# A change to a kernel

A Trainium2 kernel in raw Bass. Each change is traced through the code before it is run; then its result is given, and at the end why.

## The inputs

From the reference program:

~~~python
kernel_name = 'mk_adaln_ffn_d1_seqx_r8_534d3f'
~~~

The reference program's inputs, by name, type and shape:

~~~text
x: float32 [128, 32, 512]
cond_512: float32 [128, 64]
L0_cond_weights: float32 [4, 32, 32, 3]
L0_cond_biases: float32 [4, 32]
L0_cond_mod_w: float32 [4, 32, 64]
L0_cond_mod_b: float32 [4, 32]
L0_ffn_gate_w: float32 [16, 512]
L0_ffn_bias: float32 [16]
L0_ffn_Wg: float32 [16, 256, 512]
L0_ffn_Wu: float32 [16, 256, 512]
L0_ffn_Wd: float32 [16, 512, 256]
L0_ffn_Sg: float32 [256, 512]
L0_ffn_Su: float32 [256, 512]
L0_ffn_Sd: float32 [512, 256]
~~~

## The kernel

This version passes the check below. Parts that the changes do not touch are left out, as marked.

~~~python
from contextlib import ExitStack
import concourse.bass as bass
from concourse import mybir
P = 128
F32 = mybir.dt.float32
F32R = mybir.dt.float32r
BF16 = mybir.dt.bfloat16
I32 = mybir.dt.int32
U32 = mybir.dt.uint32
ALU = mybir.AluOpType
ACT = mybir.ActivationFunctionType
AX_X = mybir.AxisListType.X
def mk_adaln_ffn(nc, x, style, cw, cb, mod_w, mod_b, gate_w, ebias, Wg, Wu, Wd, Sg, Su, Sd, out):
    B, C, L = x.shape
    NL, _, _, K = cw.shape
    SD = style.shape[1]
    E, I, H = Wg.shape
    TOPK = 4
    T = B * C
    G = T // P
    NB = P // C
    HC = H // P
    IC = I // P
    JOB = 2 * P
    MAXJOBS = T // JOB
    assert 2 * MAXJOBS == T // P
    COLS = T // P
    PAD = 2 * P
    TAPS = (3, 6, 3, 6)
    TAP0 = (0, 3, 9, 12)
    NT = sum(TAPS)
    UP, SAME, DOWN, SQ = K, K + 1, K + 3, K + 7
    NM = K + 7
    Q = P // C
    W = 2 * L // Q
    SCALE = 1.0 / float(C * K * K) ** 0.5
    assert L == 512 and H == L and C * NB == P and 2 * I == 512 and NL == 4 and K == 3
    JOBS = TOPK * T // JOB + E
    WBANK = (2, 3, 6, 7, 0, 1)
    SHARED_WBANK = (2, 3, 6, 7, 4, 5)
    BK = (1 / 8, 3 / 8, 3 / 8, 1 / 8)
    UPK = tuple(2 * b for b in BK)
    x_rows = x.rearrange("b c l -> (b c) l")
    h_rows = nc.dram_tensor("h_rows", [T + PAD, H], F32, kind="Internal").ap()
    lists = nc.dram_tensor("lists", [P * E * COLS, 2], F32, kind="Internal").ap()
    with ExitStack() as ctx:
        def sb(name, shape, dt=F32):
            return ctx.enter_context(nc.sbuf_tensor(name, shape, dt))
        def sem(name):
            return ctx.enter_context(nc.semaphore(name))
        bank = [ctx.enter_context(nc.psum_tensor(f"bank{i}", [P, 512], F32)) for i in range(8)]
# ... lines 52 to 87 left out
        wraw = sb("wraw", [P, 2 * IC, H])
        wdraw = sb("wdraw", [P, HC, I])
# ... lines 90 to 128 left out
        cnt = sb("cnt", [P, E])
        over = sb("over", [P, E, E])
        njobs = sb("njobs", [P, E])
        before = sb("before", [P, E + 1, E])
# ... lines 133 to 141 left out
        table = sb("table", [P, E + 1, 5], I32)
# ... lines 143 to 162 left out
        S = {n: sem(n) for n in names}
        LANDS = {nc.gpsimd.engine: "pool", nc.scalar.engine: "act", nc.vector.engine: "dve", nc.tensor.engine: "pe"}
        def land(eng):
            eng.sem_inc(S[f"landed_{LANDS[eng.engine]}"], 1)
        def products(pe, hi, lo, hi_wait=None, lo_wait=None):
            for passes, wait in ((hi, hi_wait), (lo, lo_wait)):
                if wait is not None:
                    pe.wait_ge(*wait)
                for dst, a, b, start, stop in passes:
                    r = pe.matmul(dst, a, b, start=start, stop=stop)
            return r
        def in_passes(dst, fixed, data, fixed_first, first, last):
            order = (lambda f, x: (f, x)) if fixed_first else (lambda f, x: (x, f))
            hi = [(dst,) + order(f[a], x[0]) for f, x in zip(fixed, data) for a in range(2)]
            lo = [(dst,) + order(f[0], x[1]) for f, x in zip(fixed, data)]
            hi = [p + (first and n == 0, False) for n, p in enumerate(hi)]
            lo = [p + (False, last and n == len(lo) - 1) for n, p in enumerate(lo)]
            return hi, lo
        def in_lists(value, least, most):
            return nc.s_assert_within(value, least, most, skip_runtime_bounds_check_because=
                                      "an expert has at most MAXJOBS jobs, so its columns are its own in the lists")
        def routed(eng, expert):
            eng.wait_ge(S["table_ready"], 1)
            turns = eng.value_load(meta[0:1, 0:1], min_val=1, max_val=E // 2)
            experts = eng.value_load(meta[0:1, 1:2], min_val=1, max_val=E)
            with eng.Fori(0, turns) as p:
                for u in range(2):
                    i = p * 2 + u
                    def one():
                        first = eng.value_load(table[0:1, bass.ds(i, 1), 2], min_val=0, max_val=JOBS)
                        end = eng.value_load(table[0:1, bass.ds(i, 1), 3], min_val=1, max_val=JOBS)
                        expert(i, first, end, 1 - u)
                    if u == 0:
                        one()
                    else:
                        with eng.If(i < experts):
                            one()
        MATRICES = ((0, 0, K), (1, SAME, 2), (2, DOWN, 4), (None, UP, 1))
        def wbank(n, c):
            return bank[(SHARED_WBANK if isinstance(n, int) and n == 0 else WBANK)[c]]
        def matrices(eng, blocks, copy):
            for q in blocks:
                rows = slice(C * q, C * q + C)
                copy(big[rows, 0:K, q, :], mats[rows, 0:K])
                copy(big[rows, SQ:SQ + 4, q, :], mats[rows, NT:NT + 4])
                lo, hi = max(0, 2 * q - 4), min(Q, 2 * q + 2)
                copy(big[rows, UP, lo:hi, :], mats[rows, TAP0[1] + 4 - 2 * q + lo:TAP0[1] + 4 - 2 * q + hi])
                for at, many, l, back in ((SAME, 2, 2, q), (DOWN, 4, 3, 2 * q + 1)):
                    for m in range(many):
                        lo, hi = max(0, back - Q * m), min(Q, back - Q * m + TAPS[l])
                        if lo < hi:
                            tap = TAP0[l] + Q * m - back
                            r = copy(big[rows, at + m, lo:hi, :], mats[rows, tap + lo:tap + hi])
            return r
        def of_matrices(src, at, m):
            return big[:, at:at + m].rearrange("p t q c -> p (t q c)") if src is None else bank[src][:, 0:m * P]
        block = ctx.enter_context(nc.Block())
        @block.sync
        def _(sp):
# ... lines 222 to 227 left out
            sp.dma_start(gnat[:], gate_w).then_inc(S["gate_loaded"], 16)
            sp.dma_start(wraw[:, 0:IC, :], Sg.rearrange("(m p) h -> p m h", p=P)).then_inc(S["raw_loaded"], 16)
            sp.dma_start(wraw[:, IC:, :], Su.rearrange("(m p) h -> p m h", p=P)).then_inc(S["raw_loaded"], 16)
            sp.dma_start(wdraw[:], Sd.rearrange("(m p) i -> p m i", p=P)).then_inc(S["raw_loaded"], 16)
            sp.dma_start(xraw[:, 1, :], x_rows[P:2 * P, :]).then_inc(S["x_loaded1"], 16)
            for g in range(2):
# ... lines 234 to 238 left out
            def stack(g):
                sp.wait_ge(S["x1_ready"], g * 2 + 2)
                if not (isinstance(g, int) and g == 0):
                    sp.wait_ge(S["l1_done"], g * 2)
                for q, (plane, src, dst) in enumerate(((1, 0, 1), (0, 0, 0), (1, 0, 0), (0, 1, 0))):
                    n = W - src - dst
                    for b in range(NB):
                        sp.dma_start(x1[C * q:C * q + C, :, b, dst:dst + n].bitcast(F32),
                                     x1p[C * b:C * b + C, :, plane, src:src + n].bitcast(F32)).then_inc(S["x1_stacked"], 16)
            stack(0)
            def body(g, par, k, head=False, tail=0):
                if tail < 2:
                    if tail < 1:
                        sp.wait_ge(S["x0_hi"], g + 1)
                        sp.wait_ge(S["x0_lo"], g + 1)
                        sp.dma_start(xraw[:, par, :], x_rows[bass.ds(P * (g + 2), P), :]).then_inc(S[f"x_loaded{par}"], 16)
                    if tail < 1 or g < G - 1:
                        stack(g + 1)
                if not head:
                    sp.wait_ge(S["o_ready"], g)
                    sp.dma_start(out[bass.ds(P * (g - 1), P), :], orow[:, 1 - par, :]).then_inc(S[f"o_written{1 - par}"], 16)
                    if tail < 1:
                        sp.dma_start(xbase[:, 1 - par, :], x_rows[bass.ds(P * (g + 1), P), :]).then_inc(S[f"base_loaded{1 - par}"], 16)
                if tail < 2:
                    sp.wait_ge(S["h_ready"], g + 1)
                    for q in range(Q):
                        sp.dma_start(h_rows[bass.ds(P * g, P), q * (L // Q):(q + 1) * (L // Q)].rearrange("(b c) w -> c b w", b=NB),
                                     hrow[C * q:C * q + C, par]).then_inc(S[f"h_written{par}"], 16)
            body(0, 0, 0, head=True)
            body(1, 1, None)
            body(2, 0, None)
            with sp.Fori(1, (G - 4) // 2) as it:
                for u in range(2):
                    body(it * 2 + (1 + u), (1 + u) % 2, None)
            body(G - 3, 1, None)
            body(G - 2, 0, None, tail=1)
            sp.dma_start(xbase[:, 1, :], x_rows[P * (G - 1):P * G, :]).then_inc(S["base_loaded1"], 16)
            body(G - 1, 1, None, tail=1)
            body(G, 0, None, tail=2)
            sp.wait_ge(S["scattered0"], 16 * TOPK * (G // 2))
            sp.wait_ge(S["scattered1"], 16 * TOPK * (G // 2))
            sp.dma_start(all_lists[:], lists.rearrange("(p n) w -> p n w", p=P)).then_inc(S["lists_loaded"], 16)
            def load_expert(i):
                number = sp.value_load(table[0:1, bass.ds(i, 1), 0], min_val=0, max_val=E - 1)
                sp.dma_start(wraw[:, 0:IC, :], Wg[bass.ds(number, 1)].rearrange("a (m p) h -> p (a m) h", p=P)).then_inc(S["raw_loaded"], 16)
                sp.dma_start(wraw[:, IC:, :], Wu[bass.ds(number, 1)].rearrange("a (m p) h -> p (a m) h", p=P)).then_inc(S["raw_loaded"], 16)
                sp.dma_start(wdraw[:], Wd[bass.ds(number, 1)].rearrange("a (m p) i -> p (a m) i", p=P)).then_inc(S["raw_loaded"], 16)
            sp.wait_ge(S["w_t"], HC + IC)
            sp.wait_ge(S["table_ready"], 1)
            load_expert(0)
            experts = sp.value_load(meta[0:1, 1:2], min_val=1, max_val=E)
            with sp.Fori(0, experts) as i:
                sp.wait_ge(S["w_t"], (i + 2) * (HC + IC))
                load_expert(i + 1)
            sp.wait_ge(S["raw_loaded"], (experts + 2) * 48)
            sp.sem_inc(S["landed_sp"], 1)
        @block.gpsimd
        def _(pool):
            pool.iota(iota_ei[:], pattern=[[1, E]], base=0, channel_multiplier=0).then_inc(S["iota_done"], 1)
            pool.iota(iota_b[:], pattern=[[1, E + 1]], base=0, channel_multiplier=0).then_inc(S["iota_done"], 1)
            pool.iota(tok_i[:], pattern=[[0, 1]], base=0, channel_multiplier=1).then_inc(S["iota_done"], 1)
            pool.iota(pad_i[:], pattern=[[P, 2]], base=T, channel_multiplier=1).then_inc(S["iota_done"], 1)
            pool.memset(ident[:], 0.0).then_inc(S["iota_done"], 1)
# ... lines 302 to 310 left out
            for n in range(PAD // P):
                pool.dma_start(out[T + P * n:T + P * n + P, :], zrow[:]).then_inc(S[f"b_added{n}"], 16)
            def scatter(g, par):
                pool.wait_ge(S["place_ready"], g + 1)
                land(pool)
                for k in range(TOPK):
                    pool.indirect_dma_start(
                        out=lists, out_offset=bass.IndirectOffsetOnAxis(ap=place[:, par, k:k + 1], axis=0),
                        in_=entry[:, par, k, :], in_offset=None).then_inc(S[f"scattered{par}"], 16)
            with pool.Fori(0, G // 2) as it:
                for u in range(2):
# ... lines 322 to 326 left out
            def column(i):
                return pool.value_load(table[0:1, bass.ds(i, 1), 1], min_val=0, max_val=(E - 1) * COLS)
            def gather(u):
                pool.indirect_dma_start(out=xg[:, u, :], out_offset=None, in_=h_rows,
                                        in_offset=bass.IndirectOffsetOnAxis(ap=gid[:, u, :], axis=0)).then_inc(S[f"b_gathered{u}"], 16)
            start = column(0)
            for u in range(2):
                pool.tensor_copy(gid[:, u, :], all_ids[:, bass.ds(start + u, 1)]).then_inc(S["gather_id"], 1)
            pool.wait_ge(S["gather_id"], 2)
            for u in range(2):
# ... lines 337 to 339 left out
            def add(u):
                pool.indirect_dma_start(out=out, out_offset=bass.IndirectOffsetOnAxis(ap=sid[:, u, :], axis=0),
                                        in_=yb[:, u, :], in_offset=None, compute_op=ALU.add).then_inc(S[f"b_added{u}"], 16)
            def add_second(j):
                pool.wait_ge(S["scatter_id"], j * 3 + 1)
                land(pool)
                pool.tensor_copy(sid[:, 1, :], sid_next[:]).then_inc(S["scatter_id"], 1)
                pool.wait_ge(S["scatter_id"], j * 3 + 2)
                pool.wait_ge(S["b_y"], j * 2 + 2)
                land(pool)
                add(1)
            def job(j, here, ahead):
                for u in range(2):
                    pool.wait_ge(S[f"b_gathered{u}"], 16 * (j + 1))
                    land(pool)
                    pool.tensor_copy(gid[:, u, :], all_ids[:, bass.ds(ahead + u, 1)]).then_inc(S["gather_id"], 1)
                for u in range(2):
                    pool.wait_ge(S["gather_id"], j * 2 + (3 + u))
                    pool.wait_ge(S["b_xt_t"], j * 2 + (1 + u))
                    land(pool)
                    gather(u)
                add_second(j)
                pool.tensor_copy(sid_next[:], all_ids[:, bass.ds(here + 1, 1)]).then_inc(S["scatter_id"], 1)
                pool.wait_ge(S["b_added0"], 16 * (j + 1))
                land(pool)
                pool.tensor_copy(sid[:, 0, :], all_ids[:, bass.ds(here, 1)]).then_inc(S["scatter_id"], 1)
                pool.wait_ge(S["b_added1"], 16 * (j + 2))
                pool.wait_ge(S["scatter_id"], j * 3 + 4)
                pool.wait_ge(S["b_y"], j * 2 + 3)
                land(pool)
                add(0)
# ... lines 371 to 388 left out
        def _(act):
            def weights_hi(n, b, c):
                dst = wup[b][0][:, c, :] if c < HC else wdn[b][0][:, c - HC, :]
                act.wait_ge(S["w_t"], n * (HC + IC) + (c + 1))
                act.activation(dst, wbank(n, c)[:], ACT.Copy).then_inc(S["w_hi"], 1)
            for q in range(Q):
# ... lines 395 to 399 left out
            for n, (src, at, m) in enumerate(MATRICES):
                act.wait_ge(S["diag_t"], n + 1) if src is not None else act.wait_ge(S["mats_ready"], 2)
                act.activation(cwt[0][:, at:at + m, :].rearrange("p t m -> p (t m)"), of_matrices(src, at, m),
                               ACT.Copy).then_inc(S["wts_hi"], 1)
            def first_in(g, par, k):
                act.wait_ge(S[f"x_loaded{par}"], 16 * (k + 1))
                land(act)
                act.activation(x0[0][:, 1:L + 1], xraw[:, par, :], ACT.Copy, scale=own[:, 0, bass.ds(g, 1)]).then_inc(S["x0_hi"], 1)
            def evac(g, samples, src, dst, l, done):
                for n, b in enumerate(samples):
                    r = act.activation(dst[:, n], src[:, n], ACT.Identity, scale=cA[:, l, bass.ds(g * NB + b, 1)],
                                       bias=cB[:, l, bass.ds(g * NB + b, 1)])
                r.then_inc(done, 1)
            def layer0(g):
                act.wait_ge(S["l0_done"], g + 1)
                if not (isinstance(g, int) and g == 0):
                    act.wait_ge(S["x1_ready"], g * 2)
                land(act)
                act.activation(t1[:], bank[0][:].rearrange("p (w two) -> p two w", two=2), ACT.Identity,
                               scale=own[:, 1, bass.ds(g, 1)], bias=own[:, 2, bass.ds(g, 1)]).then_inc(S["t1_ready"], 1)
            def body(g, par, k, tail=0):
                early = isinstance(g, int)
                stage = not (early and g == 0)
                if tail < 1:
                    layer0(g + 1)
                if stage:
                    act.wait_ge(S["xt_t"], g)
                    act.activation(xt[0][:, 0].rearrange("p q (b c) -> p q b c", b=NB),
                                   bank[5][:].rearrange("p (b q c) -> p q b c", b=NB, q=Q), ACT.Copy).then_inc(S["xt_hi"], 1)
                if tail < 2:
                    for ph in range(2):
                        act.wait_ge(S["l1_done"], g * 2 + (ph + 1))
                        if stage:
                            act.wait_ge(S["x2_ready"], g * 4 - 2 + 2 * ph)
                        land(act)
                        evac(g, (2 * ph, 2 * ph + 1), bank[1 + ph][:].rearrange("p (b w) -> p b w", b=2),
                             t2[:, 2 * ph:2 * ph + 2, :], 1, S["t2_ready"])
                if stage:
                    act.wait_ge(S["up_done"], g)
                    if not (early and g == 1):
                        act.wait_ge(S["z_ready"], g - 1)
                    act.activation(sg[:, 0, :], bank[6][:, 0:I], ACT.Sigmoid).then_inc(S["sg_ready"], 1)
                if tail < 1 and not (early and g == G - 2):
                    act.wait_ge(S["l0_done"], g + 2)
                    first_in(g + 2, par, k[0] + 1)
                for ph in range(2):
                    if ph == 1 and stage:
                        act.wait_ge(S["zt_t"], g)
                        act.activation(zt[0][:, 0].rearrange("p c t -> p (c t)"), bank[7][:, 0:I], ACT.Copy).then_inc(S["zt_hi"], 1)
                    if tail < 2:
                        act.wait_ge(S["l2_done"], g * 2 + (ph + 1))
                        if stage:
                            act.wait_ge(S["x3_ready"], g * 4 - 2 + 2 * ph)
                        land(act)
                        evac(g, (2 * ph, 2 * ph + 1), bank[3 + ph][:].rearrange("p (b w) -> p b w", b=2),
                             t3[:, 2 * ph:2 * ph + 2, 1:W + 1], 2, S["t3_ready"])
                if stage:
                    act.wait_ge(S["logit_ready"], g)
                    if not (early and g == 1):
                        act.wait_ge(S["mask_ready"], g - 1)
                    act.activation(sig[:], logit[:], ACT.Sigmoid).then_inc(S["sig_ready"], 1)
                if tail < 2:
                    act.wait_ge(S["l3_done"], g + 1)
                    if not (early and g < 2):
                        act.wait_ge(S[f"h_written{par}"], k[0] * (16 * Q))
                        act.wait_ge(S["xt_t"], g - 1)
                    land(act)
                    evac(g, range(NB), bank[1][:].rearrange("p (b w) -> p b w", b=NB), hrow[:, par], 3, S["h_ready"])
# ... lines 468 to 475 left out
            layer0(0)
            first_in(1, 1, 0)
            for c in range(HC + IC):
                weights_hi(0, 0, c)
            for g in range(3):
                body(g, g % 2, (g // 2, (g + 1) // 2))
            with act.Fori(0, (G - 6) // 2) as it:
                body(it * 2 + 3, 1, (it + 1, it + 2))
                body(it * 2 + 4, 0, (it + 2, it + 2))
            for g in range(G - 3, G + 1):
                body(g, g % 2, (g // 2, (g + 1) // 2), tail=max(0, g - G + 2))
            def turned_in(j, u):
                act.wait_ge(S["b_xt_t"], j * 2 + (u + 1))
                act.activation(xt[0][:, u].rearrange("p c t -> p (c t)"), bank[4 + u][:], ACT.Copy).then_inc(S["b_xt_hi"], 1)
            for c in range(HC + IC):
                weights_hi(1, 1, c)
            for u in range(2):
                turned_in(0, u)
            def job(j, ahead, b):
                def w(*chunks):
                    for c in chunks if ahead is not None else ():
                        weights_hi(ahead, 1 - b, c)
                def gate(u):
                    act.wait_ge(S["b_up"], j * 2 + (u + 1))
                    act.activation(sg[:, u, :], bank[u][:, 0:I], ACT.Sigmoid).then_inc(S["b_sg"], 1)
                def z_in(u):
                    act.wait_ge(S["b_zt_t"], j * 2 + (u + 1))
                    act.activation(zt[0][:, u].rearrange("p c t -> p (c t)"), bank[2 + u][:, 0:I], ACT.Copy).then_inc(S["b_zt_hi"], 1)
                w(0, 1)
                gate(0)
                w(2, 3)
                z_in(0)
                gate(1)
                turned_in(j + 1, 0)
                w(4)
                z_in(1)
                turned_in(j + 1, 1)
                w(5)
            def expert(i, first, end, b):
                job(first, i + 2, b)
                with act.If(first + 1 < end):
                    with act.Fori(first + 1, end) as j:
                        job(j, None, b)
                land(act)
            routed(act, expert)
        @block.vector
        def _(dve):
            count = [0]
            def link(ins):
                ins.then_inc(S["dve_step"], 1)
                count[0] += 1
                dve.wait_ge(S["dve_step"], count[0])
# ... lines 528 to 550 left out
            def owns(n, a):
                for b in range(NB):
                    rows = slice(C * b, C * b + C)
                    r = dve.tensor_copy(own[rows, n, :], a[rows, 0, :].rearrange("p (g b) -> p g b", b=NB)[:, :, b])
                return r
# ... lines 556 to 591 left out
            for n, (src, at, m) in enumerate(MATRICES):
                dve.wait_ge(S["wts_hi"], n + 1)
                dve.tensor_tensor(cwt[1][:, at:at + m, :].rearrange("p t m -> p (t m)"), of_matrices(src, at, m),
                                  cwt[0][:, at:at + m, :].rearrange("p t m -> p (t m)").bitcast(F32), ALU.subtract).then_inc(S["wts_lo"], 1)
            def first_in(g, par, k):
                dve.wait_ge(S["x0_hi"], g + 1)
                dve.scalar_tensor_tensor(out=x0[1][:, 1:L + 1], in0=xraw[:, par, :], scalar=own[:, 0, bass.ds(g, 1)],
                                         in1=x0[0][:, 1:L + 1].bitcast(F32), op0=ALU.mult, op1=ALU.subtract).then_inc(S["x0_lo"], 1)
# ... lines 600 to 615 left out
            dve.tensor_tensor(gwt[:, :, 1, :], bank[6][:, 0:HC * E].rearrange("p (c e) -> p c e", c=HC),
                              gwt[:, :, 0, :].bitcast(F32), ALU.subtract).then_inc(S["wts_lo"], 1)
            def weights_lo(n, b, c):
                dst = wup[b][1][:, c, :] if c < HC else wdn[b][1][:, c - HC, :]
                hi = wup[b][0][:, c, :] if c < HC else wdn[b][0][:, c - HC, :]
                dve.wait_ge(S["w_hi"], n * (HC + IC) + (c + 1))
                dve.tensor_tensor(dst, wbank(n, c)[:], hi.bitcast(F32), ALU.subtract).then_inc(S["w_lo"], 1)
            base = [count[0], 0, None]
            def step(ins):
                base[1] += 1
                ins.then_inc(S["dve_step"], 1)
                dve.wait_ge(S["dve_step"], base[0] + base[1] if base[2] is None else base[2] + base[1])
            def split(hi, lo, src, ready):
                ins = dve.tensor_copy(hi, src)
                ins.then_inc(ready, 1)
                return lambda n: (dve.wait_ge(ready, n), dve.tensor_tensor(lo, src, hi.bitcast(F32), ALU.subtract).then_inc(ready, 1))
            def layer0(g):
                dve.wait_ge(S["t1_ready"], g + 1)
                if not (isinstance(g, int) and g == 0):
                    dve.wait_ge(S["x1_stacked"], g * (16 * Q * NB))
                split(x1p[:, 0], x1p[:, 1], t1[:], S["x1_ready"])(g * 2 + 1)
            def body(g, par, k, tail=0):
                early = isinstance(g, int)
                stage = tail < 3 and not (early and g == 0)
                if tail < 1:
                    first_in(g + 1, 1 - par, None)
                if not (early and g < 2):
                    dve.wait_ge(S["prefix_done"], g - 1)
                    dve.tensor_tensor(cum[:, 1 - par, :], cum[:, par, :], mask[:], ALU.add)
                    step(dve.tensor_tensor(pos[:], bank[7][:, 0:E], region[:], ALU.add))
                    step(dve.tensor_tensor(hotpos[:], hot[:], pos[:].rearrange("p (a e) -> p a e", a=1).broadcast_to([P, TOPK, E]), ALU.mult))
                    step(dve.reduce_sum(key[:], hotpos[:], AX_X))
                    step(dve.tensor_copy(key_i[:], key[:]))
                    dve.tensor_scalar(lane_i[:], key_i[:], P - 1, 9, ALU.bitwise_and, ALU.logical_shift_left)
                    step(dve.tensor_scalar(col_i[:], key_i[:], 7, None, ALU.logical_shift_right))
                    land(dve)
                    dve.tensor_tensor(place[:, par, :], lane_i[:], col_i[:], ALU.add).then_inc(S["place_ready"], 1)
                if tail < 1:
                    layer0(g + 1)
                if stage:
                    dve.wait_ge(S["xt_hi"], g)
                    turned = lambda a: a[:, 0].rearrange("p q (b c) -> p q b c", b=NB)
# ... lines 658 to 686 left out
                if stage:
                    dve.wait_ge(S["logits_done"], g)
                    step(dve.tensor_copy(lpart[:], bank[0][:, E:2 * E]))
                    dve.tensor_tensor(logit[:], bank[0][:, 0:E], lpart[:], ALU.add).then_inc(S["logit_ready"], 1)
                    dve.wait_ge(S["sig_ready"], g)
                    step(dve.tensor_tensor(sc[:], sig[:], biasrow[:], ALU.add))
# ... lines 693 to 699 left out
                    step(dve.tensor_tensor(hot[:], iota_e[:].rearrange("p (a e) -> p a e", a=1).broadcast_to([P, TOPK, E]),
                                           topf[:].rearrange("p (k a) -> p k a", a=1).broadcast_to([P, TOPK, E]), ALU.is_equal))
                    with nc.allow_low_precision(reason="zeros and ones"):
                        dve.reduce_sum(mask[:], hot[:].rearrange("p k e -> p e k"), AX_X).then_inc(S["mask_ready"], 1)
                    if not (early and g < 3):
                        dve.wait_ge(S[f"scattered{1 - par}"], k * (16 * TOPK))
                    dve.tensor_scalar(entry[:, 1 - par, :, 1], top[:, 0:TOPK], trec[:], None, ALU.mult)
                    step(dve.tensor_copy(entry[:, 1 - par, :, 0], tok[:].broadcast_to([P, TOPK])))
                    dve.tensor_scalar(tok[:], tok[:], float(P), None, ALU.add)
                    dve.wait_ge(S["down_done"], g)
                    dve.wait_ge(S[f"base_loaded{1 - par}"], (k + 1) * 16)
                    if not (early and g < 3):
                        dve.wait_ge(S[f"o_written{1 - par}"], k * 16)
                    dve.tensor_tensor(orow[:, 1 - par, :], xbase[:, 1 - par, :], bank[5][:], ALU.add).then_inc(S["o_ready"], 1)
            assert P * E * COLS == P << 9 and COLS * P == T and P == 1 << 7
            layer0(0)
            for c in range(HC + IC):
                weights_lo(0, 0, c)
            for g in range(3):
                body(g, g % 2, (g - 1) // 2)
            start, base[1] = base[0] + base[1], 0
            per_group = 19
            with dve.Fori(0, (G - 6) // 2) as it:
                base[2] = it * (2 * per_group) + start
                body(it * 2 + 3, 1, it + 1)
                assert base[1] == per_group, base[1]
                body(it * 2 + 4, 0, it + 1)
            base[:] = [start + (G - 6) * per_group, 0, None]
            for g in range(G - 3, G + 2):
                body(g, g % 2, (g - 1) // 2, tail=max(0, g - G + 2))
            count[0] = base[0] + base[1]
            dve.wait_ge(S["count_done"], 1)
            wide = lambda a: a.rearrange("p (i a) -> p i a", a=1).broadcast_to([P, a.shape[1], E])
            rows = lambda a: a.rearrange("p (a e) -> p a e", a=1).broadcast_to([P, E + 1, E])
            link(dve.tensor_copy(cnt[:], bank[7][:, 0:E]))
            link(dve.tensor_tensor(over[:], wide(cnt[:]), thresh[:].rearrange("p (a m) -> p a m", a=1).broadcast_to([P, E, E]), ALU.is_gt))
            some = over[:, :, 0]
            dve.tensor_tensor(spread[:, 1], before[:], rows(some), ALU.mult)
            link(dve.reduce_sum(njobs[:], over[:], AX_X))
            dve.reduce_sum(rank[:], spread[:, 1], AX_X)
            link(dve.tensor_tensor(spread[:, 0], before[:], rows(njobs[:]), ALU.mult))
            dve.reduce_sum(job0[:], spread[:, 0], AX_X)
            link(dve.tensor_tensor(found[:], wide(iota_bf[:]), rows(rank[:, 0:E]), ALU.is_equal))
            dve.tensor_scalar(beyond[:], iota_bf[:], rank[:, E:E + 1], job0[:, E:E + 1], ALU.is_ge, ALU.mult)
            dve.tensor_scalar(ahalf[:], iota_e[:, 0:E // 2], 2.0, rank[:, E:E + 1], ALU.mult, ALU.is_lt)
            link(dve.tensor_tensor(found[:], found[:], rows(some), ALU.mult))
            dve.reduce_sum(pairs[:], ahalf[:], AX_X)
            dve.tensor_tensor(spread[:, 2], found[:], rows(iota_e[:]), ALU.mult)
            link(dve.tensor_tensor(spread[:, 3], found[:], rows(job0[:, 0:E]), ALU.mult))
            dve.reduce_sum(order[:], spread[:, 2], AX_X)
            link(dve.reduce_sum(first[:], spread[:, 3], AX_X))
            dve.tensor_copy(meta[:, 0:1], pairs[:])
            dve.tensor_copy(meta[:, 1:2], rank[:, E:E + 1])
            dve.tensor_copy(meta[:, 2:3], job0[:, E:E + 1])
            dve.tensor_copy(table[:, :, 0], order[:])
            dve.tensor_scalar(table[:, :, 1], order[:], float(COLS), None, ALU.mult)
            link(dve.tensor_tensor(first[:], first[:], beyond[:], ALU.add))
            dve.tensor_copy(table[:, :, 2], first[:])
            dve.tensor_scalar(table[:, 0:E, 4], first[:, 1:E + 1], 1.0, None, ALU.subtract)
            dve.tensor_copy(table[:, 0:E, 3], first[:, 1:E + 1]).then_inc(S["table_ready"], 1)
            dve.wait_ge(S["lists_loaded"], 16)
            dve.tensor_copy(all_ids[:], all_lists[:, :, 0]).then_inc(S["ids_ready"], 1)
            def turned_in(j, u):
                dve.wait_ge(S["b_xt_hi"], j * 2 + (u + 1))
                dve.tensor_tensor(xt[1][:, u].rearrange("p c t -> p (c t)"), bank[4 + u][:],
                                  xt[0][:, u].rearrange("p c t -> p (c t)").bitcast(F32), ALU.subtract).then_inc(S["b_xt_lo"], 1)
            dve.memset(tsum[:], 0.0).then_inc(S["b_zt_lo"], 2)
            dve.memset(yb[:, 1, :], 0.0).then_inc(S["b_y"], 2)
            for c in range(HC + IC):
                weights_lo(1, 1, c)
            for u in range(2):
                turned_in(0, u)
            def job(j, ahead, b, at):
                def w(*chunks):
                    for c in chunks if ahead is not None else ():
                        weights_lo(ahead, 1 - b, c)
                def glu(u):
                    dve.wait_ge(S["b_sg"], j * 2 + (u + 1))
                    dve.tensor_tensor(z[:, u, :], sg[:, u, :], bank[u][:, 0:I], ALU.mult).then_inc(S["dve_step"], 1)
                    dve.wait_ge(S["dve_step"], j * 2 + (count[0] + u + 1))
                    dve.tensor_tensor(z[:, u, :], z[:, u, :], bank[u][:, I:2 * I], ALU.mult).then_inc(S["b_z"], 1)
                def z_in(u):
                    dve.wait_ge(S["b_zt_hi"], j * 2 + (u + 1))
                    dve.tensor_tensor(zt[1][:, u].rearrange("p c t -> p (c t)"), bank[2 + u][:, 0:I],
                                      zt[0][:, u].rearrange("p c t -> p (c t)").bitcast(F32), ALU.subtract).then_inc(S["b_zt_lo"], 1)
                def weighted(u):
                    dve.wait_ge(S["b_down"], j * 2 + (u + 1))
                    dve.wait_ge(S[f"b_added{u}"], 16 * (j + 1 + u))
                    dve.tensor_scalar(yb[:, u, :], bank[6 + u][:], all_lists[:, bass.ds(at + u, 1), 1], None,
                                      ALU.mult).then_inc(S["b_y"], 1)
                w(0, 1)
                glu(0)
                w(2, 3)
                z_in(0)
                glu(1)
                turned_in(j + 1, 0)
                w(4)
                z_in(1)
                weighted(0)
                turned_in(j + 1, 1)
                w(5)
                weighted(1)
            def expert(i, first, end, b):
                at = dve.value_load(table[0:1, bass.ds(i, 1), 1], min_val=0, max_val=(E - 1) * COLS)
                job(first, i + 2, b, at)
                with dve.If(first + 1 < end):
                    with dve.Fori(first + 1, end) as j:
                        job(j, None, b, in_lists((j - first) * 2 + at, 0, E * COLS - 2))
                land(dve)
            routed(dve, expert)
        @block.tensor
        def _(pe):
# ... lines 812 to 831 left out
            r.then_inc(S["dem_psum"], 1)
            def turn_weights(n, c):
                if c == 0:
                    pe.wait_ge(S["raw_loaded"], n * 48 + 48)
                for m in range(2 * IC if c < HC else HC):
                    src = wraw[:, m, c:H:HC] if c < HC else wdraw[:, m, P * (c - HC):P * (c - HC) + P]
                    r = pe.transpose(wbank(n, c)[:, P * m:P * m + P], src, ident[:])
                r.then_inc(S["w_t"], 1)
            def expert_passes(u, x, w, chunks, dst):
                return in_passes(dst, [[w[a][:, c, :] for a in range(2)] for c in range(chunks)],
                                 [[x[a][:, u, c, :] for a in range(2)] for c in range(chunks)], False, True, True)
            def up(u, b, dst):
                return expert_passes(u, xt, wup[b], HC, dst)
            def down(u, b, dst):
                return expert_passes(u, zt, wdn[b], IC, dst)
            def turn_z(u, dst):
                for c in range(IC):
                    r = pe.transpose(dst[:, P * c:P * c + P], z[:, u, P * c:P * c + P], ident[:])
                return r
            def layer0(g):
                if isinstance(g, int) and g == 0:
                    pe.wait_ge(S["wts_lo"], len(MATRICES))
                else:
                    pe.wait_ge(S["t1_ready"], g)
                products(pe, *taps(bank[0][:], [(k, x0, k) for k in range(K)]),
                         (S["x0_hi"], g + 1), (S["x0_lo"], g + 1)).then_inc(S["l0_done"], 1)
            def taps(dst, terms):
                return in_passes(dst, [[cwt[a][:, t, :] for a in range(2)] for t, _, _ in terms],
                                 [[planes[a][:, at:at + L] for a in range(2)] for _, planes, at in terms], True, True, True)
            def columns(dst, terms):
                return in_passes(dst, [[cwt[a][0:n, m, :] for a in range(2)] for m, n, _ in terms],
                                 [[data(a) for a in range(2)] for _, _, data in terms], True, True, True)
            def body(g, par, tail=0):
                early = isinstance(g, int)
                stage = tail < 3 and not (early and g == 0)
                if not (early and g < 2):
                    pe.wait_ge(S["mask_ready"], g - 1)
                    pe.wait_ge(S["zt_lo"], g - 1)
                    pe.matmul(bank[7][:, 0:E], tri[:], mask[:], start=True, stop=False)
                    pe.matmul(bank[7][:, 0:E], ones[:], cum[:, par, :], start=False, stop=True).then_inc(S["prefix_done"], 1)
                if tail < 1:
                    if not (early and g < 2):
                        pe.wait_ge(S["logit_ready"], g - 1)
                    layer0(g + 1)
                if stage:
                    pe.wait_ge(S["h_ready"], g)
                    if not (early and g == 1):
                        pe.wait_ge(S["o_ready"], g - 1)
                    for c in range(HC):
                        r = pe.transpose(bank[5][:, P * c:P * c + P], hrow[:, 1 - par, c, :], ident[:])
                    r.then_inc(S["xt_t"], 1)
                if tail < 2:
                    if stage:
                        pe.wait_ge(S["h_ready"], g)
                        pe.wait_ge(S["t2_ready"], g * 2)
                    for ph in range(2):
                        both = slice(2 * ph, 2 * ph + 2)
                        products(pe, *columns(bank[1 + ph][:].rearrange("p (b w) -> p b w", b=2),
                                              [(UP, P, lambda a: x1[:, a, both, :])]),
                                 (S["x1_stacked"], (g + 1) * (16 * Q * NB))).then_inc(S["l1_done"], 1)
                if stage:
                    if not (early and g == 1):
                        pe.wait_ge(S["z_ready"], g - 1)
                    products(pe, *up(0, 0, bank[6][:]), (S["xt_hi"], g), (S["xt_lo"], g)).then_inc(S["up_done"], 1)
                if tail < 2:
                    if stage:
                        pe.wait_ge(S["t3_ready"], g * 2)
                    for ph in range(2):
# ... lines 900 to 912 left out
                if stage:
                    if tail < 1:
                        pe.wait_ge(S["t1_ready"], g + 2)
                    elif not (early and g == 1):
                        pe.wait_ge(S["logit_ready"], g - 1)
                    for c in range(HC):
                        if c == HC - 1:
# ... lines 920 to 933 left out
            pe.wait_ge(S["sqrt_done"], 1)
            for c in range(HC + IC):
                turn_weights(0, c)
            for g in range(3):
                body(g, g % 2)
            with pe.Fori(0, (G - 6) // 2) as it:
                body(it * 2 + 3, 1)
                body(it * 2 + 4, 0)
            body(G - 3, 1)
            body(G - 2, 0)
            body(G - 1, 1, tail=1)
            body(G, 0, tail=2)
            body(G + 1, 1, tail=3)
            pe.wait_ge(S["place_ready"], G)
            pe.matmul(bank[7][:, 0:E], ones[:], cum[:, G % 2, :], start=True, stop=True).then_inc(S["count_done"], 1)
            def turn_in(j, u):
                pe.wait_ge(S[f"b_gathered{u}"], 16 * (j + 1))
                if isinstance(j, int):
                    pe.wait_ge(S["o_ready"], G)
                else:
                    pe.wait_ge(S["b_xt_lo"], j * 2 + (u - 1))
                for c in range(HC):
                    r = pe.transpose(bank[4 + u][:, P * c:P * c + P], xg[:, u, P * c:P * c + P], ident[:])
                r.then_inc(S["b_xt_t"], 1)
            for c in range(HC + IC):
                turn_weights(1, c)
            for u in range(2):
                turn_in(0, u)
            pe.wait_ge(S["w_lo"], 2 * (HC + IC))
            def job(j, ahead, b):
                def w(*chunks):
                    for c in chunks if ahead is not None else ():
                        turn_weights(ahead, c)
                def w_taken(n):
                    if ahead is not None:
                        pe.wait_ge(S["w_lo"], ahead * (HC + IC) + n)
                pe.wait_ge(S["b_zt_lo"], j * 2 + 2)
                w(0, 1)
                products(pe, *up(0, b, bank[0][:]), (S["b_xt_hi"], j * 2 + 1), (S["b_xt_lo"], j * 2 + 1)).then_inc(S["b_up"], 1)
                pe.wait_ge(S["b_y"], j * 2 + 2)
                w(2, 3)
                of_hi, of_lo = up(1, b, bank[1][:])
                products(pe, of_hi, [], (S["b_xt_hi"], j * 2 + 2))
                w_taken(1)
                pe.wait_ge(S["b_z"], j * 2 + 1)
                turn_z(0, bank[2]).then_inc(S["b_zt_t"], 1)
                products(pe, [], of_lo, None, (S["b_xt_lo"], j * 2 + 2)).then_inc(S["b_up"], 1)
                turn_in(j + 1, 0)
                w(4)
                w_taken(3)
                products(pe, *down(0, b, bank[6][:]), (S["b_zt_hi"], j * 2 + 1), (S["b_zt_lo"], j * 2 + 3)).then_inc(S["b_down"], 1)
                pe.wait_ge(S["b_z"], j * 2 + 2)
                turn_z(1, bank[3]).then_inc(S["b_zt_t"], 1)
                turn_in(j + 1, 1)
                w(5)
                w_taken(4)
                products(pe, *down(1, b, bank[7][:]), (S["b_zt_hi"], j * 2 + 2), (S["b_zt_lo"], j * 2 + 4)).then_inc(S["b_down"], 1)
                w_taken(HC + IC)
            def expert(i, first, end, b):
                job(first, i + 2, b)
                with pe.If(first + 1 < end):
                    with pe.Fori(first + 1, end) as j:
                        job(j, None, b)
                land(pe)
            routed(pe, expert)
_INS = ["x", "cond_512", "L0_cond_weights", "L0_cond_biases", "L0_cond_mod_w", "L0_cond_mod_b", "L0_ffn_gate_w",
        "L0_ffn_bias", "L0_ffn_Wg", "L0_ffn_Wu", "L0_ffn_Wd", "L0_ffn_Sg", "L0_ffn_Su", "L0_ffn_Sd"]
def kernel(**inputs):
# ... lines 1002 to 1007 left out
    for name in _INS:
        a = _np.ascontiguousarray(inputs[name])
        arrays[f"in_{name}"] = a
        args.append(nc.dram_tensor(f"in_{name}", a.shape, _mybir.dt.from_np(a.dtype), kind="ExternalInput").ap())
    B, C, L = inputs["x"].shape
    out = nc.dram_tensor("out_rows", [B * C + 256, L], _mybir.dt.float32, kind="ExternalOutput").ap()
# ... lines 1014 to 1017 left out
~~~

## The check

Each version is built for the chip and then run in the instruction-level simulator with its race detector on. The run must end, and the outputs must be finite and agree with the reference within bounds. A version can fail by a data race, a semaphore race, a deadlock, NaN or inf, wrong values, a read of memory that it has not written, or a refusal by the build. The simulator fills memory that was never written with NaN and refuses most reads of bytes that still belong to an earlier tile.

## Change 1, to the kernel above

~~~diff
--- before.py
+++ after.py
@@ -36,8 +36,8 @@
     SCALE = 1.0 / float(C * K * K) ** 0.5
     assert L == 512 and H == L and C * NB == P and 2 * I == 512 and NL == 4 and K == 3
     JOBS = TOPK * T // JOB + E
-    WBANK = (2, 3, 6, 7, 0, 1)
-    SHARED_WBANK = (2, 3, 6, 7, 4, 5)
+    WBANK = (2, 3, 6, 7, 0, 2)
+    EARLY_WBANK = ((2, 3, 6, 7, 4, 5), (1, 2, 3, 6, 0, 4))
     BK = (1 / 8, 3 / 8, 3 / 8, 1 / 8)
     UPK = tuple(2 * b for b in BK)
     x_rows = x.rearrange("b c l -> (b c) l")
@@ -199,7 +199,7 @@
                             one()
         MATRICES = ((0, 0, K), (1, SAME, 2), (2, DOWN, 4), (None, UP, 1))
         def wbank(n, c):
-            return bank[(SHARED_WBANK if isinstance(n, int) and n == 0 else WBANK)[c]]
+            return bank[(EARLY_WBANK[n] if isinstance(n, int) else WBANK)[c]]
         def matrices(eng, blocks, copy):
             for q in blocks:
                 rows = slice(C * q, C * q + C)
@@ -264,9 +264,15 @@
                     for q in range(Q):
                         sp.dma_start(h_rows[bass.ds(P * g, P), q * (L // Q):(q + 1) * (L // Q)].rearrange("(b c) w -> c b w", b=NB),
                                      hrow[C * q:C * q + C, par]).then_inc(S[f"h_written{par}"], 16)
+            def load_expert(number):
+                sp.dma_start(wraw[:, 0:IC, :], Wg[bass.ds(number, 1)].rearrange("a (m p) h -> p (a m) h", p=P)).then_inc(S["raw_loaded"], 16)
+                sp.dma_start(wraw[:, IC:, :], Wu[bass.ds(number, 1)].rearrange("a (m p) h -> p (a m) h", p=P)).then_inc(S["raw_loaded"], 16)
+                sp.dma_start(wdraw[:], Wd[bass.ds(number, 1)].rearrange("a (m p) i -> p (a m) i", p=P)).then_inc(S["raw_loaded"], 16)
             body(0, 0, 0, head=True)
             body(1, 1, None)
             body(2, 0, None)
+            sp.wait_ge(S["w_t"], HC + IC)
+            load_expert(0)
             with sp.Fori(1, (G - 4) // 2) as it:
                 for u in range(2):
                     body(it * 2 + (1 + u), (1 + u) % 2, None)
@@ -278,18 +284,11 @@
             sp.wait_ge(S["scattered0"], 16 * TOPK * (G // 2))
             sp.wait_ge(S["scattered1"], 16 * TOPK * (G // 2))
             sp.dma_start(all_lists[:], lists.rearrange("(p n) w -> p n w", p=P)).then_inc(S["lists_loaded"], 16)
-            def load_expert(i):
-                number = sp.value_load(table[0:1, bass.ds(i, 1), 0], min_val=0, max_val=E - 1)
-                sp.dma_start(wraw[:, 0:IC, :], Wg[bass.ds(number, 1)].rearrange("a (m p) h -> p (a m) h", p=P)).then_inc(S["raw_loaded"], 16)
-                sp.dma_start(wraw[:, IC:, :], Wu[bass.ds(number, 1)].rearrange("a (m p) h -> p (a m) h", p=P)).then_inc(S["raw_loaded"], 16)
-                sp.dma_start(wdraw[:], Wd[bass.ds(number, 1)].rearrange("a (m p) i -> p (a m) i", p=P)).then_inc(S["raw_loaded"], 16)
-            sp.wait_ge(S["w_t"], HC + IC)
             sp.wait_ge(S["table_ready"], 1)
-            load_expert(0)
             experts = sp.value_load(meta[0:1, 1:2], min_val=1, max_val=E)
             with sp.Fori(0, experts) as i:
                 sp.wait_ge(S["w_t"], (i + 2) * (HC + IC))
-                load_expert(i + 1)
+                load_expert(sp.value_load(table[0:1, bass.ds(i + 1, 1), 0], min_val=0, max_val=E - 1))
             sp.wait_ge(S["raw_loaded"], (experts + 2) * 48)
             sp.sem_inc(S["landed_sp"], 1)
         @block.gpsimd
@@ -484,11 +483,11 @@
                 body(it * 2 + 4, 0, (it + 2, it + 2))
             for g in range(G - 3, G + 1):
                 body(g, g % 2, (g // 2, (g + 1) // 2), tail=max(0, g - G + 2))
+            for c in range(HC + IC):
+                weights_hi(1, 1, c)
             def turned_in(j, u):
                 act.wait_ge(S["b_xt_t"], j * 2 + (u + 1))
                 act.activation(xt[0][:, u].rearrange("p c t -> p (c t)"), bank[4 + u][:], ACT.Copy).then_inc(S["b_xt_hi"], 1)
-            for c in range(HC + IC):
-                weights_hi(1, 1, c)
             for u in range(2):
                 turned_in(0, u)
             def job(j, ahead, b):
@@ -509,8 +508,8 @@
                 turned_in(j + 1, 0)
                 w(4)
                 z_in(1)
+                w(5)
                 turned_in(j + 1, 1)
-                w(5)
             def expert(i, first, end, b):
                 job(first, i + 2, b)
                 with act.If(first + 1 < end):
@@ -637,8 +636,6 @@
             def body(g, par, k, tail=0):
                 early = isinstance(g, int)
                 stage = tail < 3 and not (early and g == 0)
-                if tail < 1:
-                    first_in(g + 1, 1 - par, None)
                 if not (early and g < 2):
                     dve.wait_ge(S["prefix_done"], g - 1)
                     dve.tensor_tensor(cum[:, 1 - par, :], cum[:, par, :], mask[:], ALU.add)
@@ -706,6 +703,9 @@
                     dve.tensor_scalar(entry[:, 1 - par, :, 1], top[:, 0:TOPK], trec[:], None, ALU.mult)
                     step(dve.tensor_copy(entry[:, 1 - par, :, 0], tok[:].broadcast_to([P, TOPK])))
                     dve.tensor_scalar(tok[:], tok[:], float(P), None, ALU.add)
+                if tail < 1 and not (early and g == G - 2):
+                    first_in(g + 2, par, None)
+                if stage:
                     dve.wait_ge(S["down_done"], g)
                     dve.wait_ge(S[f"base_loaded{1 - par}"], (k + 1) * 16)
                     if not (early and g < 3):
@@ -713,6 +713,7 @@
                     dve.tensor_tensor(orow[:, 1 - par, :], xbase[:, 1 - par, :], bank[5][:], ALU.add).then_inc(S["o_ready"], 1)
             assert P * E * COLS == P << 9 and COLS * P == T and P == 1 << 7
             layer0(0)
+            first_in(1, 1, None)
             for c in range(HC + IC):
                 weights_lo(0, 0, c)
             for g in range(3):
@@ -731,7 +732,8 @@
             dve.wait_ge(S["count_done"], 1)
             wide = lambda a: a.rearrange("p (i a) -> p i a", a=1).broadcast_to([P, a.shape[1], E])
             rows = lambda a: a.rearrange("p (a e) -> p a e", a=1).broadcast_to([P, E + 1, E])
-            link(dve.tensor_copy(cnt[:], bank[7][:, 0:E]))
+            dve.tensor_copy(cnt[:, 1:E], bank[7][:, 1:E])
+            link(dve.tensor_scalar(cnt[:, 0:1], bank[7][:, 0:1], 1.0, None, ALU.max))
             link(dve.tensor_tensor(over[:], wide(cnt[:]), thresh[:].rearrange("p (a m) -> p a m", a=1).broadcast_to([P, E, E]), ALU.is_gt))
             some = over[:, :, 0]
             dve.tensor_tensor(spread[:, 1], before[:], rows(some), ALU.mult)
@@ -757,6 +759,8 @@
             dve.tensor_copy(table[:, :, 2], first[:])
             dve.tensor_scalar(table[:, 0:E, 4], first[:, 1:E + 1], 1.0, None, ALU.subtract)
             dve.tensor_copy(table[:, 0:E, 3], first[:, 1:E + 1]).then_inc(S["table_ready"], 1)
+            for c in range(HC + IC):
+                weights_lo(1, 1, c)
             dve.wait_ge(S["lists_loaded"], 16)
             dve.tensor_copy(all_ids[:], all_lists[:, :, 0]).then_inc(S["ids_ready"], 1)
             def turned_in(j, u):
@@ -765,8 +769,6 @@
                                   xt[0][:, u].rearrange("p c t -> p (c t)").bitcast(F32), ALU.subtract).then_inc(S["b_xt_lo"], 1)
             dve.memset(tsum[:], 0.0).then_inc(S["b_zt_lo"], 2)
             dve.memset(yb[:, 1, :], 0.0).then_inc(S["b_y"], 2)
-            for c in range(HC + IC):
-                weights_lo(1, 1, c)
             for u in range(2):
                 turned_in(0, u)
             def job(j, ahead, b, at):
@@ -795,9 +797,9 @@
                 turned_in(j + 1, 0)
                 w(4)
                 z_in(1)
+                w(5)
                 weighted(0)
                 turned_in(j + 1, 1)
-                w(5)
                 weighted(1)
             def expert(i, first, end, b):
                 at = dve.value_load(table[0:1, bass.ds(i, 1), 1], min_val=0, max_val=(E - 1) * COLS)
@@ -943,6 +945,9 @@
             body(G - 2, 0)
             body(G - 1, 1, tail=1)
             body(G, 0, tail=2)
+            pe.wait_ge(S["logit_ready"], G)
+            for c in range(HC + IC):
+                turn_weights(1, c)
             body(G + 1, 1, tail=3)
             pe.wait_ge(S["place_ready"], G)
             pe.matmul(bank[7][:, 0:E], ones[:], cum[:, G % 2, :], start=True, stop=True).then_inc(S["count_done"], 1)
@@ -955,11 +960,9 @@
                 for c in range(HC):
                     r = pe.transpose(bank[4 + u][:, P * c:P * c + P], xg[:, u, P * c:P * c + P], ident[:])
                 r.then_inc(S["b_xt_t"], 1)
-            for c in range(HC + IC):
-                turn_weights(1, c)
+            pe.wait_ge(S["w_lo"], 2 * (HC + IC))
             for u in range(2):
                 turn_in(0, u)
-            pe.wait_ge(S["w_lo"], 2 * (HC + IC))
             def job(j, ahead, b):
                 def w(*chunks):
                     for c in chunks if ahead is not None else ():
@@ -968,6 +971,7 @@
                     if ahead is not None:
                         pe.wait_ge(S["w_lo"], ahead * (HC + IC) + n)
                 pe.wait_ge(S["b_zt_lo"], j * 2 + 2)
+                w_taken(0)
                 w(0, 1)
                 products(pe, *up(0, b, bank[0][:]), (S["b_xt_hi"], j * 2 + 1), (S["b_xt_lo"], j * 2 + 1)).then_inc(S["b_up"], 1)
                 pe.wait_ge(S["b_y"], j * 2 + 2)
@@ -984,11 +988,10 @@
                 products(pe, *down(0, b, bank[6][:]), (S["b_zt_hi"], j * 2 + 1), (S["b_zt_lo"], j * 2 + 3)).then_inc(S["b_down"], 1)
                 pe.wait_ge(S["b_z"], j * 2 + 2)
                 turn_z(1, bank[3]).then_inc(S["b_zt_t"], 1)
+                w(5)
                 turn_in(j + 1, 1)
-                w(5)
                 w_taken(4)
                 products(pe, *down(1, b, bank[7][:]), (S["b_zt_hi"], j * 2 + 2), (S["b_zt_lo"], j * 2 + 4)).then_inc(S["b_down"], 1)
-                w_taken(HC + IC)
             def expert(i, first, end, b):
                 job(first, i + 2, b)
                 with pe.If(first + 1 < end):
~~~

### Trace

**Step 1. The hunks in order.**
1. `WBANK` chunk 5 moves from bank 1 to bank 2. `SHARED_WBANK` becomes `EARLY_WBANK`, with a row for n=0 and a row for n=1.
2. `wbank` picks `EARLY_WBANK[n]` for every int n.
3. SP: `load_expert` takes a number. `load_expert(0)` is issued after `body(2, ...)`, behind `w_t >= HC + IC`.
4. SP: the later load and wait go; the loop reads the table at `i + 1`.
5. ACT: `weights_hi(1, 1, c)` stands before a definition only; `w(5)` goes before `turned_in(j + 1, 1)`.
6. DVE: `first_in(g + 1)` leaves the start of `body`; `first_in(g + 2, par)` enters before the `down_done` wait, and `first_in(1, 1, None)` precedes the loops.
7. DVE: `cnt` is made by two instructions, with column 0 at least 1.
8. DVE: `weights_lo(1, 1, c)` moves before `lists_loaded`; `w(5)` moves before `weighted(0)`.
9. PE: `turn_weights(1, c)` sits between `body(G)` and `body(G + 1)`, behind `logit_ready >= G`; the `w_lo` wait precedes `turn_in(0, u)`.
10. PE: `w_taken(0)` opens `job`, `w(5)` precedes `turn_in(j + 1, 1)`, and the closing `w_taken(HC + IC)` goes.

**Step 2. Sizes and the n=0 row.** HC = 4 and IC = 2, so there are six chunks. `EARLY_WBANK[0]` is (2, 3, 6, 7, 4, 5), the old shared row. The routed calls pass `i + 2` with `i = p * 2 + u`, a loop value, so only n=0 and n=1 reach the early rows.

**Step 3. Early load of expert 0.** Could it overwrite the shared weights, or mix in `raw_loaded`? The shared loads bring 48. PE passes its 48 wait before `w_t` can reach 6, and PE completes in program order, so `w_t = 6` means that all reads of `wraw` and `wdraw` are over. Expert 0 then brings 96, which `turn_weights(1, 0)` awaits. Later loads wait for `w_t` 12, 18 and so on. The closing sum (experts + 2) * 48 still counts shared, one early and `experts` loop loads. Whether a left-out buffer is a view of `wraw` is not visible.

**Step 4. Is expert 0 really position 0?** The old code loaded the number in `table[0]`. Now `tensor_scalar(cnt[:, 0:1], bank[7][:, 0:1], 1.0, None, ALU.max)` gives expert 0 a count of at least 1. If `thresh` starts at 0 (its fill is left out), expert 0 always has a job and rank 0, and `order[0]` is 0. With no tokens its job reads padding entries, as partly filled jobs do; the list initialisation is left out. `JOBS` has E spare jobs.

The first `cnt` copy has no semaphore of its own. Does the link on the second cover it? The Trainium skill's VectorE page warns that back-to-back instructions do not make a read safe without a semaphore or an intervening instruction. Here the next reader waits for the second instruction's completion, and the VectorE queue is strict FIFO. The first is therefore finished. One link remains, so `count[0]` is unchanged.

**Step 5. `first_in` counts.** DVE now runs 1 before the loops and g+2 for g = 0 to G-3: groups 2 to G-1, each once. g = G-2 is excluded and G-1 has tail 1. Group 0 is in the left-out part, since the old body began with group 1. Parity of g+2 equals `par`. No `step` is added, so `per_group` stays 19.

Trip 0: ACT `first_in(2)` waits `l0_done >= 2`; PE `layer0(1)` needs `x0_lo >= 2`, given by `first_in(1)` before the loop. SP loads row block 2 on `x0_lo >= 1`. DVE then waits `x0_hi >= 3`. No cycle.

Middle trip g=5: PE `layer0(7)` in body 6 needs `x0_lo >= 8`, from DVE body 5, before its `down_done` wait. SP loads block 7 in body 5 on `x0_lo >= 6`, from DVE body 3. Again no cycle.

Can DVE overwrite `x0[1]` under PE? `x0_hi >= g + 3` follows ACT's wait for `l0_done >= g + 2`, the end of PE's last reader. Can ACT overwrite `x0[0]` under DVE? That `l0_done` needed `x0_lo >= g + 2`. Both close.

**Step 6. n=1 banks (1, 2, 3, 6, 0, 4) after `body(G)`.** Are any still being read? In the printed lines, banks 1 to 4 were last drained by ACT evacuations for group G-1; `h_ready >= G` was awaited in `body(G)` and ACT is in order. Bank 6 is read by the gate and `z` before the z transposes, so before logits. Bank 0 is read by `lpart` and `logit`; `logit_ready >= G` is on the latter. Banks 5 and 7, still live for `orow` and the prefix and count, are not in the row. Lines within `body` that are left out could read other banks; nothing printed does.

Deadlock? `logit_ready` G needs only `logits_done` from `body(G)`, ahead of the wait. ACT reaches `weights_hi(1)` after its `body(G)`. DVE reaches `weights_lo(1)` after the table, whose `count_done` comes from PE without any `w_lo` wait before it. It closes.

**Step 7. Into the jobs.** `turn_in(0, 0)` and `turn_in(0, 1)` write banks 4 and 5: chunk 5 left bank 4 by `w_lo >= 12`, and bank 5 is free at `o_ready >= G`. Bank 7's count is read before `table_ready`, which PE awaits in `routed`.

**Step 8. Chunk 5 in bank 2.** In job j, `turn_z(0, bank[2])` fills bank 2, and ACT and DVE drain it in `z_in(0)`. Does `w(5)` come too soon? The preceding `down(0)` waits `b_zt_lo >= j * 2 + 3`; with the initial 2 that is `z_in(0)` of job j. PE is in order, so bank 2 is free.

Next expert's `w(0)` also writes bank 2: `w_taken(0)` waits `w_lo >= (i + 2) * 6`. For i = 0 it is 12; for i = 1 it is 18, all six chunks of the previous `ahead`. The same wait covers the weights that `up` reads.

**Step 9. A second job of the same expert, `ahead` None.** All `w_taken` are empty and the closing wait is gone. Is anything unguarded? `up(0)` writes bank 0, which held chunk 4: it follows `b_zt_lo >= j * 2 + 2`, set by the previous job's `z_in(1)`, and DVE does `w(4)` before `z_in(1)`. `turn_z(0)` writes bank 2, which held chunk 5: it waits `b_z >= j * 2 + 1`, and DVE's `glu(0)` comes after the previous job's `w(5)`. DVE's low part waited for `w_hi`, so ACT is finished too. Banks 3, 6 and 7 were released by `w_taken(3)` and `w_taken(4)` in the first job.

**Step 10. Order of `w(5)` across engines.** PE: `turn_z(1)`, `w(5)`, `turn_in(j + 1, 1)`. ACT: `z_in(1)`, `w(5)`, `turned_in`. DVE: `z_in(1)`, `w(5)`, `weighted(0)`, `turned_in`. `down(0)` was issued before `w(5)`, so `weighted(0)` is fed. `turn_in(j + 1, 1)` waits `b_xt_lo >= j * 2 + 2`, already past. No cycle. `wup[1 - b]` is overwritten only after transposes that follow PE's last use.

**Step 11. Weighing.** No fault was found. The riskiest access is chunk 5 in bank 2 with the final wait removed; `w_taken(0)` closes it for the next expert, and the DVE order before `b_z` for a further job. The remaining doubt is unseen aliases of `wraw` or `wup[1]` and left-out body lines. A pass is forecast.

Verdict before the run: it passes the check (chance of passing: 83 in 100).

### Result

The version failed with a data race.

~~~text
PsumBankConflict: PSUM bank conflict (core 0): PE WRITE(bank2) and the earlier Activation READ(bank2) both use PSUM bank 2, partitions 0-31, and nothing orders them: the earlier instruction is Activation instruction #34 and engine PE is only synchronized with Activation instructions through #33.
Prior Instruction I-890 : ACT Activation wait:S[w_t]>=1 out=[dt.float32r@wup0_hi_set:[[2048, 128], [1, 512]]] in=[dt.float32@bank2_set:[[512, 128], [1, 512]], 0, 1, 0] func=ActivationFunctionType.Copy  update:S[w_hi]++1
Current Instruction I-3533 :  PE Matmult wait:S[x1_stacked]>=256 out=[dt.float32@bank2_set:[[512, 128], [1, 512]]] in=[dt.float32r@x1_set+512:[[2048, 128], [1, 512]], dt.float32r@cwt_hi_set+384:[[1280, 128], [1, 128]]] start_tensor_calc=True stop_tensor_calc=False tile_size=(128, 128) tile_position=(0, 0) 
~~~

## Trying a fix

The PE write waits for `x1_stacked` >= 256, so it is layer 1 of group 0, `ph` 1, in bank 2. The unordered read, Activation #34, is `weights_hi(0, 0, 0)`: `EARLY_WBANK[0][0]` is bank 2. Formerly DVE ran every `weights_lo(0, 0, c)`, each after `w_hi`, before `first_in(1)` raised `x0_lo` to 2. `layer0(1)` in PE's `body(0)` awaits that count, so it freed banks 2 to 7. The change issues `first_in(1, 1, None)` before those reads; PE's `x0_hi` >= 2 reaches only ACT's `first_in`, just ahead of the weights. A repair must put both engines' reads back before `x0_lo` 2. Reordering on DVE covers all six banks without another wait. Later `first_in` calls skip only the `orow` read, which `o_ready` guards.

~~~diff
--- before.py
+++ after.py
@@ -714,7 +714,7 @@
             assert P * E * COLS == P << 9 and COLS * P == T and P == 1 << 7
             layer0(0)
-            first_in(1, 1, None)
             for c in range(HC + IC):
                 weights_lo(0, 0, c)
+            first_in(1, 1, None)
             for g in range(3):
                 body(g, g % 2, (g - 1) // 2)
~~~

`x0_lo` 2 now follows all six `weights_lo(0, 0, c)`, and through `w_hi` the ACT copies, so group 0's layer 1 finds bank 2 drained. PE issues the six turns before `body(0)`, so the longer wait closes no cycle; counts and `per_group` stay. The other bank handovers recount cleanly. What remains is a fault hidden behind this one: left-out aliases of `wraw` or the second weight set under the early load. Chance of passing: 83 in 100.

The patched version passed the check.

The run confirms that the race is gone and values pass; the patched version was not run on a chip. The patch cures the fault, giving up the overlap of `first_in(1)` with the shared weights: PE's `layer0(1)` again waits for them. The cause's "must put both engines' reads back before `x0_lo` 2" is too strong: a PE wait for all six `w_lo` before layer 1 would serve. The recount of the other bank handovers, and the first `x0_lo` count, rest in part on lines that are left out. No hunk is proven alone.

## Why change 1 failed

Two engines on one PSUM bank and quadrant need a semaphore path from the end of the earlier access to the start of the later one, here from a read to a write. That is the rule of the Trainium skill's PSUM page, and the check applies it. Before the change the path was incidental: a wait for the second `x0` low part also stood behind the shared weights. On a chip an overlap raises `PSUM_COLLISION`, and a product landing first overwrites weights not yet copied. The chip timing is not run.

The trace in hindsight. Step 5 went wrong by omission. Its counts and its two overwriting checks hold, but it traced `first_in(1)` only for counts, cycles and overwriting of `x0`. It did not ask what else the old place of `first_in` had ordered. Step 2 noted that the n=0 row was the old shared row, and no step followed its banks to their next writers in `body(0)`.

The printed code showed it: `turn_weights(0, c)` fills `EARLY_WBANK[0]`, and layer 1 then writes `bank[1 + ph]` with `stage` false at g = 0, so the `h_ready` and `t2_ready` waits are skipped. Listing the waits that remain would have shown that none depends on a `weights_hi` or a `weights_lo`. Step 11's ranking of chunk 5 in the jobs as the riskiest access was therefore wrong.

To carry over. When an instruction that raises a semaphore moves earlier on its engine, list every wait on that semaphore and check which accesses between the new and old places, and which accesses of other engines awaited there, it had ordered before later conflicting accesses to the same memory or PSUM bank. Each such pair needs some other ordering path.
